# A change to a kernel

A Trainium2 kernel in raw Bass. Each change is traced through the code before it is run; then its result is given, and at the end why.

## The inputs

The reference program's inputs, by name, type and shape:

~~~text
x: float32 [32, 512, 56, 56]
L0_conv_fc_w: float32 [32, 512]
L0_conv_abn_g: float32 [32]
L0_conv_abn_b: float32 [32]
L0_conv_abn_m: float32 [32]
L0_conv_abn_v: float32 [32]
L0_conv_ch_w: float32 [512, 32]
L0_conv_ch_b: float32 [512]
L0_conv_fl_w: float32 [512, 32]
L0_conv_fl_b: float32 [512]
L0_conv_kn_w: float32 [4, 32]
L0_conv_kn_b: float32 [4]
L0_conv_weight: float32 [4, 512, 512]
L0_conv_bn_g: float32 [512]
L0_conv_bn_b: float32 [512]
L0_conv_bn_m: float32 [512]
L0_conv_bn_v: float32 [512]
~~~

## The kernel

This version passes the check below.

~~~python
import concourse.bass as bass
from concourse import mybir
from contextlib import ExitStack
P = 128
GROUP = 16
HIDDEN = 32
KERNELS = 4
CHUNKS = 7
RING = 2 * CHUNKS
BANKS = 7
HEAD_PADDING = 12
X_SCALE = 256.0
W_TOP = 2.0 ** 15
GN_EPS = 1e-5
BN_EPS = 1e-5
def columns(ct):
    sizes = [("fc", ct * HIDDEN), ("heads", (2 * ct + KERNELS) * (HIDDEN + 1)),
             ("bn_v", ct), ("abn_v", HIDDEN), ("abn_g", HIDDEN), ("abn_b", HIDDEN), ("abn_m", HIDDEN),
             ("bn_g", ct), ("bn_b", ct), ("bn_m", ct), ("ident", P)]
    at, where = 0, {}
    for name, n in sizes:
        where[name] = (at, at + n)
        at += n
    return where, at
class Turn:
    def __init__(self, engine, i):
        self.engine, self.i, self.known = engine, i, {}
    def at(self, per_turn, c):
        if isinstance(self.i, int):
            return self.i * per_turn + c
        if per_turn not in self.known:
            self.known[per_turn] = self.engine.snap(self.i * per_turn)
        return self.known[per_turn] + c
def build(nc, x, wt, par, out):
    f32, f16 = mybir.dt.float32, mybir.dt.float16
    ALU, ACT, AX = mybir.AluOpType, mybir.ActivationFunctionType, mybir.AxisListType
    B, C, HW = x.shape
    CT = C // P
    COLS = HW // CHUNKS
    TURNS = B // 2
    HEADS = 2 * CT + KERNELS
    where, n_par = columns(CT)
    x_d = x.rearrange("b (t p) n -> b p t n", p=P)
    out_d = out.rearrange("b (t p) n -> b p t n", p=P)
    ctx = ExitStack()
    with ctx:
        def sb(name, shape, dt=f32):
            return ctx.enter_context(nc.sbuf_tensor(name, shape, dt))
        def sem(name):
            return ctx.enter_context(nc.semaphore(name))
        xs = sb("x_ring", [P, 2, CT, HW])
        xn = sb("x_norm", [P, 2, CT, COLS])
        xhi = sb("x_hi", [P, 2, CT, COLS], f16)
        xlo = sb("x_lo", [P, 2, CT, COLS], f16)
        y = sb("y", [P, 2, CT, COLS])
        w = sb("weight", [P, CT, KERNELS, CT, P])
        mix = sb("mixed_weight", [P, CT, CT, P])
        whi = sb("w_hi", [P, 2, CT, CT, P], f16)
        wlo = sb("w_lo", [P, 2, CT, CT, P], f16)
        pa = sb("params", [P, n_par])
        ones = sb("ones", [P, P])
        bst = sb("chunk_stats", [P, 2, CT, CHUNKS, 6])
        SQ = 32
        mv = sb("mean_var", [P, SQ // 2, 2])
        turned = sb("turned_mean_var", [P, SQ])
        group_sum = sb("group_sums", [P, 2, SQ // GROUP])
        back = sb("group_mean_rows", [P, 2, SQ // GROUP, GROUP])
        away = sb("turned_deviation", [P, SQ])
        spread = sb("turned_spread", [P, SQ])
        grouped = sb("group_mean_var", [P, 2, SQ // 2, 2])
        gm = sb("group_mean", [P, CT])
        dev = sb("mean_deviation", [P, CT])
        ve = sb("var_eps", [P, CT])
        ln = sb("ln_var", [P, CT])
        r0 = sb("rstd_guess", [P, CT])
        tmp = sb("newton", [P, CT])
        rstd = sb("rstd", [P, CT])
        nscale = sb("norm_scale", [P, 2, CT])
        nbias = sb("norm_bias", [P, 2, CT])
        pooled = sb("pooled", [P, CT])
        fcp = sb("fc_pooled", [P, CT, HIDDEN])
        padding = sb("padding", [P, HEAD_PADDING])
        fcs = sb("fc_sums", [P, HIDDEN])
        hid = sb("hidden", [P, HIDDEN + 1])
        prod = sb("head_products", [P, HEADS, HIDDEN + 1])
        fca = sb("fc_scaled", [P, CT, HIDDEN])
        hbias = sb("hidden_bias", [P, HIDDEN])
        z = sb("logits", [P, HEADS])
        kmax = sb("kernel_max", [P, 1])
        ez = sb("exp_logits", [P, HEADS])
        sig = sb("sigmoids", [P, 2 * CT])
        ksum = sb("kernel_sum", [P, 1])
        katt = sb("kernel_att", [P, KERNELS])
        catt = sb("channel_att_scaled", [P, CT])
        oscale = sb("out_scale", [P, 2, CT])
        V36 = CT + HIDDEN
        v_all = sb("bn_vars", [P, V36])
        ln_all = sb("bn_ln", [P, V36])
        r_all = sb("bn_guess", [P, V36])
        t_all = sb("bn_newton", [P, V36])
        rs_all = sb("bn_rstd", [P, V36])
        inv = sb("bn_scale", [P, CT])
        arow = sb("abn_scale", [P, HIDDEN])
        obias = sb("out_bias", [P, CT])
        wsum = sb("weight_abs_sums", [P, CT])
        wsum1 = sb("weight_abs_sum", [P, 1])
        wtop = sb("weight_top", [1, 1])
        wall = sb("weight_top_all", [P, 1])
        wscale = sb("weight_scale", [P, 1])
        acc = [ctx.enter_context(nc.psum_tensor(f"product_{k}", [P, 512], f32)) for k in range(BANKS)]
        small = ctx.enter_context(nc.psum_tensor("small", [P, 512], f32))
        hid_p = small[:, 256:256 + HIDDEN]
        top_row, top_all = small[0:1, 64:64 + P], small[:, 200:201]
        BLOCK_W = KERNELS * CT * P
        xn_free = xn[:, :, :, :].rearrange("p a t n -> p (a t n)")[:, 0:BLOCK_W]
        xhi0 = whi[:, 1].rearrange("p o t c -> p (o t c)")[:, 0:CT * COLS].rearrange("p (t n) -> p t n", t=CT)
        xlo0 = wlo[:, 1].rearrange("p o t c -> p (o t c)")[:, 0:CT * COLS].rearrange("p (t n) -> p t n", t=CT)
        xn0 = y[:, 1]
        awake = ones[:, :].bitcast(f16)
        def by_block(tile):
            return tile[:, :, :, :].rearrange("p o t c -> p o (t c)")
        def p_(name):
            return pa[:, where[name][0]:where[name][1]]
        def ring(slot):
            u, n = divmod(slot, CHUNKS)
            return xs[:, u, :, n * COLS:(n + 1) * COLS]
        params_in = sem("params_in")
        weight_in = [sem(f"weight_in_{o}") for o in range(CT)]
        piece_in = [sem(f"piece_in_{j}") for j in range(4 * CT)]
        tile_stats = sem("tile_stats")
        chunk_in = [sem(f"chunk_in_{k}") for k in range(RING)]
        chunk_out = [sem(f"chunk_out_{k}") for k in range(RING)]
        order = sem("vector_order")
        stats_done = sem("stats_done")
        wsum_ready = sem("wsum_ready")
        catt_ready = sem("catt_ready")
        oscale_ready = sem("oscale_ready")
        first_w_ready = sem("first_w_ready")
        wtop_ready = sem("wtop_ready")
        const_ready = sem("const_ready")
        means_ready = sem("means_ready")
        mv_clear = sem("mv_clear")
        var_ready = sem("var_ready")
        norm_ready = sem("norm_ready")
        pooled_ready = sem("pooled_ready")
        logits_ready = sem("logits_ready")
        att_ready = sem("att_ready")
        mix_ready = sem("mix_ready")
        first_mix_ready = sem("first_mix_ready")
        wlo_ready = sem("wlo_ready")
        lo_ready = sem("lo_ready")
        add_done = sem("add_done")
        ln_ready = sem("ln_ready")
        guess_ready = sem("guess_ready")
        exp_ready = sem("exp_ready")
        mix0_ready = sem("mix0_ready")
        whi_ready = sem("whi_ready")
        abs_done = sem("abs_done")
        first_whi_ready = sem("first_whi_ready")
        xn_ready = sem("xn_ready")
        first_xn_ready = sem("first_xn_ready")
        hi_ready = sem("hi_ready")
        evac_done = sem("evac_done")
        bn_order = sem("bn_order")
        bn_vars_ready = sem("bn_vars_ready")
        bn_guess_ready = sem("bn_guess_ready")
        bn_ready = sem("bn_ready")
        fca_ready = sem("fca_ready")
        xn0_ready = sem("xn0_ready")
        first_hi_ready = sem("first_hi_ready")
        first_mix0_ready = sem("first_mix0_ready")
        residual_in = sem("residual_in")
        tail_biased = sem("tail_biased")
        tail_done = [sem(f"tail_done_{t}") for t in range(CT)]
        tail_out = [sem(f"tail_out_{t}") for t in range(CT)]
        mm_done = sem("mm_done")
        top_moved = sem("top_moved")
        hid_done = sem("hid_done")
        block = ctx.enter_context(nc.Block())
        NORM_AHEAD, SPLIT_AHEAD = 2, 1
        EARLY_ADDS = CHUNKS
        PIECES = [(0, 0, 1), (0, 1, 3), (0, 3, 5), (0, 5, 7), (1, 0, 2), (1, 2, 4), (1, 4, 6), (1, 6, 7),
                  (2, 0, 1), (2, 1, 3), (2, 3, 5), (2, 5, 7), (3, 0, 2), (3, 2, 4), (3, 4, 6), (3, 6, 7)]
        @block.sync
        def _(sp):
            def load(b, slot):
                n = slot % CHUNKS
                sp.dma_start(ring(slot), x_d[b, :, :, n * COLS:(n + 1) * COLS]).then_inc(chunk_in[slot], 16)
            for j, (t, n, end) in enumerate(PIECES):
                cols = slice(n * COLS, end * COLS)
                sp.dma_start(xs[:, 0, t, cols], x_d[0, :, t, cols]).then_inc(piece_in[j], 16)
            sp.dma_start(pa[:, :], par).then_inc(params_in, 16)
            for o in range(CT):
                sp.dma_start(w[:, o], wt[:, o]).then_inc(weight_in[o], 16)
            for slot in range(CHUNKS, RING):
                load(1, slot)
            def refill(s):
                if s < 2:
                    sp.wait_ge(first_hi_ready, CT * (s + 1))
                if s == 0:
                    sp.wait_ge(xn0_ready, CT)
                elif s == 1:
                    sp.wait_ge(first_xn_ready, 1)
                else:
                    sp.wait_ge(xn_ready, s + 1)
                load(2, s)
            def product_alone(s):
                sp.wait_ge(evac_done, BANKS + CT * (s + 1))
                sp.dma_start(out_d[0, :, :, s * COLS:(s + 1) * COLS], y[:, s % 2]).then_inc(chunk_out[s], 16)
            def first_half():
                refill(0)
                refill(1)
                refill(2)
                product_alone(0)
                product_alone(1)
                for s in range(3, CHUNKS):
                    refill(s)
                    product_alone(s - 1)
                product_alone(CHUNKS - 1)
            def body(i, last, first=False):
                turn = Turn(sp, i)
                if first:
                    first_half()
                for s in range(EARLY_ADDS if first else 0, RING - 1 if last else RING):
                    n = s % CHUNKS
                    b = 2 * i + s // CHUNKS
                    sp.wait_ge(add_done, turn.at(2 * RING, 4 + 2 * (s + 1)))
                    sp.dma_start(out_d[b, :, :, n * COLS:(n + 1) * COLS], ring(s)).then_inc(chunk_out[s], 16)
                    if not last:
                        sp.wait_ge(chunk_out[s], turn.at(16, 16))
                        load(b + 2, s)
            body(0, False, True)
            with sp.Fori(1, TURNS - 1) as i:
                body(i, False)
            body(TURNS - 1, True)
            for t in range(CT):
                sp.wait_ge(tail_done[t], 1)
                sp.dma_start(out_d[B - 1, :, t, (CHUNKS - 1) * COLS:], ring(RING - 1)[:, t]).then_inc(tail_out[t], 16)
            for s in range(RING):
                sp.wait_ge(chunk_out[s], 16 * (TURNS if s < RING - 1 else TURNS - 1))
            for t in range(CT):
                sp.wait_ge(tail_out[t], 16)
        @block.scalar
        def _(act):
            def norm(turn, f, t, fresh=False):
                u = f // CHUNKS % 2
                if t == 0:
                    act.wait_ge(norm_ready, turn.at(2, f // CHUNKS + 1))
                    if not fresh:
                        act.wait_ge(lo_ready, turn.at(RING, f - 1))
                ins = nc.scalar.activation(xn[:, f % 2, t], ring(f % RING)[:, t], ACT.Identity,
                                           bias=nbias[:, u, t:t + 1], scale=nscale[:, u, t:t + 1])
                if t == CT - 1:
                    ins.then_inc(xn_ready, 1)
            def split(turn, f):
                act.wait_ge(xn_ready, turn.at(RING, f + 1))
                nc.scalar.activation(xhi[:, f % 2], xn[:, f % 2], ACT.Copy).then_inc(hi_ready, 1)
            def evacuate(turn, s, t, first):
                k = 4 * s + t
                u = s // CHUNKS
                act.wait_ge(mm_done, turn.at(4 * RING, k + 1))
                if first and s < 2 + EARLY_ADDS:
                    if s >= 2 and t == 0:
                        act.wait_ge(chunk_out[s - 2], 16)
                elif t % 2 == 0:
                    act.wait_ge(add_done, turn.at(2 * RING, 2 * s + t // 2 + 1))
                nc.scalar.activation(y[:, s % 2, t], acc[k % BANKS][:, 0:COLS], ACT.Identity,
                                     bias=obias[:, t:t + 1], scale=oscale[:, u, t:t + 1]).then_inc(evac_done, 1)
            def guess(turn, b):
                act.wait_ge(var_ready, turn.at(2, b + 1))
                nc.scalar.activation(ln[:, :], ve[:, :], ACT.Ln).then_inc(ln_ready, 1)
                act.wait_ge(ln_ready, turn.at(2, b + 2))
                nc.scalar.activation(r0[:, :], ln[:, :], ACT.Exp, scale=-0.5).then_inc(guess_ready, 1)
            def exponentials(turn, b):
                act.wait_ge(logits_ready, turn.at(2, b + 1))
                nc.scalar.activation(ez[:, :], z[:, :], ACT.Exp, scale=-1.0).then_inc(exp_ready, 1)
            def first_mix(turn, b):
                act.wait_ge(att_ready, turn.at(2, b + 1))
                if b or not isinstance(turn.i, int):
                    act.wait_ge(wlo_ready, turn.at(2, b))
                nc.scalar.activation(by_block(mix), w[:, :, 0].rearrange("p o t c -> p o (t c)"), ACT.Copy,
                                     scale=katt[:, 0:1]).then_inc(mix0_ready, 1)
            def split_weight(turn, b):
                act.wait_ge(mix_ready, turn.at(2, b))
                for t in range(CT):
                    nc.scalar.activation(whi[:, b % 2, :, t], mix[:, :, t], ACT.Copy,
                                         scale=catt[:, t:t + 1]).then_inc(whi_ready, 1)
            def top(o):
                act.wait_ge(weight_in[o], 16)
                if o:
                    act.wait_ge(abs_done, o)
                nc.scalar.activation(xn_free, w[:, o].rearrange("p k t c -> p (k t c)"), ACT.Abs,
                                     accum_out=wsum[:, o:o + 1]).then_inc(abs_done, 1)
            def first_hi(s, t):
                if s == 0 and t == 0:
                    act.wait_ge(norm_ready, 1)
                nc.scalar.activation(xhi0[:, t] if s == 0 else xhi[:, 1, t], ring(s)[:, t], ACT.Identity,
                                     bias=nbias[:, 0, t:t + 1], scale=nscale[:, 0, t:t + 1]).then_inc(first_hi_ready, 1)
            def mix_first(o):
                if o == 2:
                    act.wait_ge(att_ready, 1)
                nc.scalar.activation(mix[:, o], w[:, o, 0], ACT.Copy,
                                     scale=katt[:, 0:1]).then_inc(first_mix0_ready, 1)
            def weight_hi(o):
                if o == 0:
                    act.wait_ge(catt_ready, 1)
                act.wait_ge(first_mix_ready, o + 1)
                for t in range(CT):
                    nc.scalar.activation(whi[:, 0, o, t], mix[:, o, t], ACT.Copy,
                                         scale=catt[:, t:t + 1]).then_inc(first_whi_ready, 1)
            act.preload_act_table_set("natural_log_exp_and_others")
            act.sem_inc(evac_done, BANKS)
            act.sem_inc(ln_ready, 1)
            act.sem_inc(guess_ready, 1)
            act.sem_inc(whi_ready, CT)
            act.sem_inc(mix0_ready, 1)
            act.sem_inc(xn_ready, 2)
            act.sem_inc(hi_ready, 2)
            start = Turn(act, 0)
            act.wait_ge(bn_vars_ready, 1)
            nc.scalar.activation(ln_all[:, :], v_all[:, :], ACT.Ln).then_inc(bn_guess_ready, 1)
            act.wait_ge(bn_guess_ready, 1)
            nc.scalar.activation(r_all[:, :], ln_all[:, :], ACT.Exp, scale=-0.5).then_inc(bn_guess_ready, 1)
            guess(start, 0)
            top(0)
            top(1)
            first_hi(0, 0)
            exponentials(start, 0)
            top(2)
            top(3)
            first_hi(0, 1)
            first_hi(0, 2)
            first_hi(0, 3)
            weight_hi(0)
            mix_first(2)
            weight_hi(1)
            for t in range(CT):
                first_hi(1, t)
            mix_first(3)
            weight_hi(2)
            weight_hi(3)
            for t in range(CT):
                norm(start, 2, t, True)
            split(start, 2)
            act.wait_ge(oscale_ready, 1)
            def body(i, last, first=False):
                turn = Turn(act, i)
                early = {"guess": (3, 3), "exp": (4, 2), "mix": (4, 2), "split": (5, 3)}
                usual = {"guess": (3, 0), "exp": (4, 0), "mix": (4, 1), "split": (5, 2)}
                for s in range(RING):
                    n, b = s % CHUNKS, s // CHUNKS + 1
                    prepare = not (last and b == 2)
                    at = early if first and b == 1 else usual
                    for t in range(CT):
                        if t == 0 and not (first and s < 2) and not (last and s + SPLIT_AHEAD >= RING):
                            split(turn, s + SPLIT_AHEAD)
                        if not (last and s == RING - 1):
                            evacuate(turn, s, t, first)
                        if last and s == RING - 2:
                            nc.scalar.activation(ring(s + 1)[:, t], ring(s + 1)[:, t], ACT.Identity,
                                                 bias=obias[:, t:t + 1]).then_inc(tail_biased, 1)
                        if not (first and s == 0) and not (last and s + NORM_AHEAD >= RING):
                            norm(turn, s + NORM_AHEAD, t)
                        if prepare:
                            if (n, t) == at["guess"]:
                                guess(turn, b)
                            if (n, t) == at["exp"]:
                                exponentials(turn, b)
                            if (n, t) == at["mix"]:
                                first_mix(turn, b)
                            if (n, t) == at["split"]:
                                split_weight(turn, b)
            body(0, False, True)
            with act.Fori(1, TURNS - 1) as i:
                body(i, False)
            body(TURNS - 1, True)
        @block.vector
        def _(dve):
            done = [0]
            def step(ins):
                done[0] += 1
                ins.then_inc(order, 1)
            def after(turn, younger=0):
                dve.wait_ge(order, turn.at(2 * STEPS, done[0] - younger))
            STEPS = 28 + CT
            def stats(turn, f, t):
                if t == 0:
                    loads_before = f // RING + (1 if f % RING >= CHUNKS else 0)
                    dve.wait_ge(chunk_in[f % RING], turn.at(16, 16 * loads_before))
                ins = nc.vector.bn_stats(bst[:, f // CHUNKS % 2, t, f % CHUNKS], ring(f % RING)[:, t])
                if t == CT - 1:
                    ins.then_inc(stats_done, 1)
            def piece_stats(j):
                t, n, end = PIECES[j]
                dve.wait_ge(piece_in[j], 16)
                for n in range(n, end):
                    ins = nc.vector.bn_stats(bst[:, 0, t, n], ring(n)[:, t])
                    if t == CT - 1:
                        ins.then_inc(stats_done, 1)
                    elif n == CHUNKS - 1:
                        ins.then_inc(tile_stats, 1)
                if end < CHUNKS:
                    return
                if t == CT - 1:
                    stats_complete(start, 0)
                else:
                    dve.wait_ge(tile_stats, t + 1)
                    if t == 0:
                        dve.wait_ge(mv_clear, 2)
                ins = nc.vector.bn_aggr(mv[:, t], bst[:, 0, t].rearrange("p c k -> p (c k)"))
                if t == CT - 1:
                    ins.then_inc(means_ready, 1)
            def split(turn, f):
                dve.wait_ge(hi_ready, turn.at(RING, f + 1))
                nc.vector.tensor_tensor(xlo[:, f % 2], xn[:, f % 2], xhi[:, f % 2], ALU.subtract).then_inc(lo_ready, 1)
            def add(turn, s, half):
                dve.wait_ge(evac_done, turn.at(4 * RING, BANKS + 4 * s + 2 * half + 2))
                two = slice(2 * half, 2 * half + 2)
                nc.vector.tensor_tensor(ring(s)[:, two], ring(s)[:, two], y[:, s % 2, two], ALU.add).then_inc(add_done, 1)
            def newton(turn, r, guess_, v, t):
                step(nc.vector.tensor_tensor(t, guess_, guess_, ALU.mult))
                after(turn)
                step(nc.vector.tensor_tensor(t, t, v, ALU.mult))
                after(turn)
                step(nc.vector.tensor_scalar(t, t, -0.5, 1.5, ALU.mult, ALU.add))
                after(turn)
                step(nc.vector.tensor_tensor(r, guess_, t, ALU.mult))
                after(turn)
            def stats_complete(turn, b):
                dve.wait_ge(stats_done, turn.at(RING, CHUNKS * (b + 1)))
            def channel_means(turn, b):
                for t in range(CT):
                    ins = nc.vector.bn_aggr(mv[:, t], bst[:, b % 2, t].rearrange("p c k -> p (c k)"))
                ins.then_inc(means_ready, 1)
            def halves(tile):
                return tile.rearrange("p (g c) -> p g c", c=GROUP)
            def group_mean(turn, b):
                dve.wait_ge(means_ready, turn.at(2, b + 1))
                step(nc.vector.transpose(turned[:, :], mv[:, :, :].rearrange("p t k -> p (t k)")))
                after(turn)
                step(nc.vector.reduce_sum(group_sum[:, 0], halves(turned[:, :]), AX.X))
                after(turn)
                step(nc.vector.tensor_scalar(back[:, 0], group_sum[:, 0].unsqueeze(2).to_broadcast([P, SQ // GROUP, GROUP]),
                                             1.0 / GROUP, None, ALU.mult))
                after(turn)
            def group_var(turn, b):
                step(nc.vector.tensor_tensor(away[:, :], turned[:, :], back[:, 0].rearrange("p g c -> p (g c)"), ALU.subtract))
                after(turn)
                step(nc.vector.tensor_tensor(spread[:, :], away[:, :], away[:, :], ALU.mult))
                after(turn)
                step(nc.vector.reduce_sum(group_sum[:, 1], halves(spread[:, :]), AX.X))
                after(turn)
                step(nc.vector.tensor_scalar(back[:, 1], group_sum[:, 1].unsqueeze(2).to_broadcast([P, SQ // GROUP, GROUP]),
                                             1.0 / GROUP, None, ALU.mult))
                after(turn)
                step(nc.vector.transpose(grouped[:, :, :, :].rearrange("p j t k -> p (j t k)"),
                                         back[:, :, :, :].rearrange("p j g c -> p (j g c)")))
                after(turn)
                nc.vector.scalar_tensor_tensor(out=ve[:, :], in0=grouped[:, 0, 0:CT, 1], scalar=GN_EPS,
                                               in1=grouped[:, 1, 0:CT, 0], op0=ALU.add,
                                               op1=ALU.add).then_inc(var_ready, 1)
                step(nc.vector.tensor_tensor(dev[:, :], mv[:, 0:CT, 0], grouped[:, 0, 0:CT, 0], ALU.subtract))
                step(nc.vector.tensor_copy(gm[:, :], grouped[:, 0, 0:CT, 0]))
            def norms(turn, b):
                u = b % 2
                dve.wait_ge(guess_ready, turn.at(2, b + 2))
                newton(turn, rstd[:, :], r0[:, :], ve[:, :], tmp[:, :])
                step(nc.vector.tensor_tensor(pooled[:, :], dev[:, :], rstd[:, :], ALU.mult))
                step(nc.vector.tensor_scalar(nscale[:, u], rstd[:, :], X_SCALE, None, ALU.mult))
                after(turn, 1)
                step(nc.vector.tensor_tensor(fcp[:, :, :], fca[:, :, :],
                                             pooled[:, :].unsqueeze(2).to_broadcast([P, CT, HIDDEN]), ALU.mult))
                after(turn)
                nc.vector.tensor_reduce(fcs[:, :], fcp[:, :, :].rearrange("p t a -> p a t"), AX.X,
                                        ALU.add).then_inc(pooled_ready, 1)
                nc.vector.scalar_tensor_tensor(out=nbias[:, u], in0=gm[:, :], scalar=-1.0, in1=nscale[:, u],
                                               op0=ALU.mult, op1=ALU.mult).then_inc(norm_ready, 1)
            def logits(turn, b):
                dve.wait_ge(hid_done, turn.at(2, b + 1))
                step(nc.vector.tensor_tensor(hid[:, 0:HIDDEN], hid_p, hbias[:, :], ALU.add))
                after(turn)
                step(nc.vector.scalar_tensor_tensor(out=prod[:, :, :],
                                                    in0=hid[:, :].unsqueeze(1).to_broadcast([P, HEADS, HIDDEN + 1]),
                                                    scalar=0.0, in1=p_("heads").rearrange("p (j a) -> p j a", a=HIDDEN + 1),
                                                    op0=ALU.max, op1=ALU.mult))
                after(turn)
                step(nc.vector.tensor_reduce(z[:, :], prod[:, :, :], AX.X, ALU.add))
                after(turn)
                step(nc.vector.reduce_max(kmax[:, :], z[:, 2 * CT:HEADS], AX.X))
                after(turn)
                nc.vector.tensor_scalar(z[:, 2 * CT:HEADS], z[:, 2 * CT:HEADS], kmax[:, 0:1], -1.0,
                                        ALU.subtract, ALU.mult).then_inc(logits_ready, 1)
            def attentions(turn, b):
                dve.wait_ge(exp_ready, turn.at(2, b + 1))
                step(nc.vector.reduce_sum(ksum[:, :], ez[:, 2 * CT:HEADS], AX.X))
                step(nc.vector.tensor_scalar(sig[:, :], ez[:, 0:2 * CT], 1.0, None, ALU.add))
                after(turn, 1)
                step(nc.vector.reciprocal(ksum[:, :], ksum[:, :]))
                after(turn, 1)
                step(nc.vector.reciprocal(sig[:, :], sig[:, :]))
                after(turn, 1)
                nc.vector.tensor_scalar(katt[:, :], ez[:, 2 * CT:HEADS], ksum[:, 0:1], None,
                                        ALU.mult).then_inc(att_ready, 1)
            def scaled_attentions(turn, b):
                after(turn)
                step(nc.vector.tensor_tensor(oscale[:, b % 2], sig[:, CT:2 * CT], inv[:, :], ALU.mult))
                return nc.vector.tensor_scalar(catt[:, :], sig[:, 0:CT], wscale[:, 0:1], None, ALU.mult)
            def mix_kernel(turn, b, k):
                if k == 1:
                    dve.wait_ge(att_ready, turn.at(2, b + 1))
                    dve.wait_ge(mix0_ready, turn.at(2, b + 1))
                else:
                    after(turn)
                ins = nc.vector.scalar_tensor_tensor(out=by_block(mix), in0=w[:, :, k].rearrange("p o t c -> p o (t c)"),
                                                     scalar=katt[:, k:k + 1], in1=by_block(mix),
                                                     op0=ALU.mult, op1=ALU.add)
                if k == KERNELS - 1:
                    ins.then_inc(mix_ready, 1)
                else:
                    step(ins)
            def split_weight(turn, b, t):
                if t == 0:
                    dve.wait_ge(mix_ready, turn.at(2, b))
                dve.wait_ge(whi_ready, turn.at(2 * CT, CT * b + t + 1))
                ins = nc.vector.scalar_tensor_tensor(out=wlo[:, b % 2, :, t], in0=mix[:, :, t], scalar=catt[:, t:t + 1],
                                                     in1=whi[:, b % 2, :, t], op0=ALU.mult, op1=ALU.subtract)
                if t == CT - 1:
                    ins.then_inc(wlo_ready, 1)
                else:
                    step(ins)
            start = Turn(dve, 0)
            dve.sem_inc(add_done, 4 + 2 * EARLY_ADDS)
            for k in range(HEAD_PADDING):
                nc.vector.memset(padding[:, k:k + 1], 0.0)
            nc.vector.memset(mv[:, :, :], 0.0).then_inc(mv_clear, 1)
            nc.vector.memset(hid[:, HIDDEN:HIDDEN + 1], 1.0).then_inc(mv_clear, 1)
            nc.vector.memset(ones[:, :], 1.0).then_inc(const_ready, 1)
            for j in range(len(PIECES)):
                piece_stats(j)
            group_mean(start, 0)
            group_var(start, 0)
            dve.wait_ge(fca_ready, 1)
            norms(start, 0)
            def add_kernel(o, k):
                if k == 1 and o > 1:
                    dve.wait_ge(first_mix0_ready, o - 1)
                else:
                    after(start)
                ins = nc.vector.scalar_tensor_tensor(out=mix[:, o], in0=w[:, o, k], scalar=katt[:, k:k + 1],
                                                     in1=mix[:, o], op0=ALU.mult, op1=ALU.add)
                if k == KERNELS - 1:
                    ins.then_inc(first_mix_ready, 1)
                else:
                    step(ins)
            def first_split(o):
                dve.wait_ge(first_mix_ready, o + 1)
                for t in range(CT):
                    dve.wait_ge(first_whi_ready, CT * o + t + 1)
                    nc.vector.scalar_tensor_tensor(out=wlo[:, 0, o, t], in0=mix[:, o, t], scalar=catt[:, t:t + 1],
                                                   in1=whi[:, 0, o, t],
                                                   op0=ALU.mult, op1=ALU.subtract).then_inc(first_w_ready, 1)
            def first_norm(t):
                if t == 0:
                    dve.wait_ge(norm_ready, 1)
                nc.vector.tensor_scalar(xn0[:, t], ring(0)[:, t], nscale[:, 0, t:t + 1], nbias[:, 0, t:t + 1],
                                        ALU.mult, ALU.add).then_inc(xn0_ready, 1)
            dve.wait_ge(bn_ready, 1)
            first_norm(0)
            logits(start, 0)
            attentions(start, 0)
            dve.wait_ge(att_ready, 1)
            for o in (0, 1):
                dve.wait_ge(weight_in[o], 16)
                step(nc.vector.tensor_scalar(mix[:, o], w[:, o, 0], katt[:, 0:1], None, ALU.mult))
                if o == 0:
                    for k in range(1, KERNELS):
                        add_kernel(0, k)
            dve.wait_ge(abs_done, CT)
            nc.vector.reduce_sum(wsum1[:, :], wsum[:, :], AX.X).then_inc(wsum_ready, 1)
            add_kernel(1, 1)
            dve.wait_ge(top_moved, 1)
            nc.vector.reduce_max(wtop[:, :], top_row, AX.X).then_inc(wtop_ready, 1)
            first_norm(1)
            dve.wait_ge(top_moved, 2)
            step(nc.vector.tensor_scalar(wall[:, :], top_all, 1e-30, None, ALU.max))
            after(start)
            step(nc.vector.reciprocal(wscale[:, :], wall[:, :]))
            after(start)
            nc.vector.tensor_scalar(catt[:, :], sig[:, 0:CT], wscale[:, 0:1], W_TOP, ALU.mult,
                                    ALU.mult).then_inc(catt_ready, 1)
            add_kernel(1, 2)
            add_kernel(1, 3)
            dve.wait_ge(catt_ready, 1)
            first_split(0)
            step(nc.vector.tensor_scalar(wscale[:, :], wscale[:, :], W_TOP, None, ALU.mult))
            dve.wait_ge(weight_in[2], 16)
            add_kernel(2, 1)
            first_split(1)
            add_kernel(2, 2)
            add_kernel(2, 3)
            dve.wait_ge(weight_in[3], 16)
            add_kernel(3, 1)
            add_kernel(3, 2)
            add_kernel(3, 3)
            first_norm(2)
            first_norm(3)
            first_split(2)
            dve.wait_ge(xn0_ready, CT)
            dve.wait_ge(first_hi_ready, CT)
            nc.vector.tensor_tensor(xlo0, xn0, xhi0, ALU.subtract).then_inc(lo_ready, 1)
            first_split(3)
            step(nc.vector.tensor_scalar(inv[:, :], inv[:, :], wall[:, 0:1], 1.0 / (W_TOP * X_SCALE), ALU.mult, ALU.mult))
            after(start)
            nc.vector.tensor_tensor(oscale[:, 0], sig[:, CT:2 * CT], inv[:, :], ALU.mult).then_inc(oscale_ready, 1)
            dve.wait_ge(first_hi_ready, 2 * CT)
            dve.wait_ge(first_xn_ready, 1)
            nc.vector.tensor_tensor(xlo[:, 1], xn[:, 1], xhi[:, 1], ALU.subtract).then_inc(lo_ready, 1)
            dve.sem_inc(wlo_ready, 1)
            split(start, 2)
            before = done[0]
            def stats_at(s, t):
                u, n = divmod(s, CHUNKS)
                near, far = CHUNKS * (u + 1), CHUNKS * (u + 2)
                whole = {(0, 0): near + 3, (0, 2): near + 4, (1, 0): near + 5, (1, 3): near + 6,
                         (2, 2): far, (4, 0): far + 1, (6, 2): far + 2}
                return [(whole[n, t], tile) for tile in range(CT)] if (n, t) in whole else []
            def first_stats_at(s, t):
                whole = {(0, 0): 7, (0, 1): 8, (0, 2): 9, (0, 3): 10, (2, 2): 11, (2, 3): 12, (3, 0): 13,
                         (3, 2): 14, (5, 0): 15, (6, 2): 16}
                return [(whole[s, t], tile) for tile in range(CT)] if (s, t) in whole else []
            def body(i, last, first=False):
                turn = Turn(dve, i)
                done[0] = before
                early = {"means": (3, 1), "mean": (3, 1), "var": (3, 1), "norms": (4, 0), "logits": (4, 2),
                         "att": (4, 3), "mix": [(5, 0), (5, 1), (5, 2)], "split": {(6, 0): (0, 1, 2, 3)}}
                usual = {"means": (2, 0), "mean": (2, 1), "var": (3, 0), "norms": (3, 1), "logits": (3, 3),
                         "att": (4, 1), "mix": [(4, 2), (5, 0), (5, 1)], "split": {(5, 3): (0, 1), (6, 0): (2, 3)}}
                for s in range(RING):
                    n, b = s % CHUNKS, s // CHUNKS + 1
                    prepare = not (last and b == 2)
                    at = early if first and b == 1 else usual
                    for t in range(CT):
                        if (n, t) == (2, 0) and prepare and at is usual:
                            stats_complete(turn, b)
                        if t == 0 and s and not (first and s - 1 < EARLY_ADDS):
                            add(turn, s - 1, 1)
                        for f, tile in (first_stats_at if first and s < CHUNKS else stats_at)(s, t):
                            if not (last and f >= RING):
                                stats(turn, f, tile)
                        if prepare and (n, t) == at["norms"]:
                            norms(turn, b)
                        if prepare and (n, t) == at["att"]:
                            attentions(turn, b)
                            step(scaled_attentions(turn, b))
                        if t == 1 and not (first and s < 2) and not (last and s + SPLIT_AHEAD >= RING):
                            split(turn, s + SPLIT_AHEAD)
                        if t == 2 and not (first and s < EARLY_ADDS) and not (last and s == RING - 1):
                            add(turn, s, 0)
                        if prepare:
                            if (n, t) == at["means"]:
                                if at is early:
                                    stats_complete(turn, b)
                                channel_means(turn, b)
                            if (n, t) == at["mean"]:
                                group_mean(turn, b)
                            if (n, t) == at["var"]:
                                group_var(turn, b)
                            if (n, t) == at["logits"]:
                                logits(turn, b)
                            if (n, t) in at["mix"]:
                                mix_kernel(turn, b, 1 + at["mix"].index((n, t)))
                            if (n, t) in at["split"]:
                                for j in at["split"][n, t]:
                                    split_weight(turn, b, j)
                    if s == CHUNKS - 1:
                        assert done[0] - before == STEPS, done[0] - before
                if not last:
                    add(turn, RING - 1, 1)
                    return
                for t in range(CT):
                    k = CT * (RING - 1) + t
                    dve.wait_ge(tail_biased, t + 1)
                    dve.wait_ge(mm_done, turn.at(4 * RING, k + 1))
                    nc.vector.scalar_tensor_tensor(out=ring(RING - 1)[:, t], in0=acc[k % BANKS][:, 0:COLS],
                                                   scalar=oscale[:, 1, t:t + 1], in1=ring(RING - 1)[:, t],
                                                   op0=ALU.mult, op1=ALU.add).then_inc(tail_done[t], 1)
            body(0, False, True)
            with dve.Fori(1, TURNS - 1) as i:
                body(i, False)
            body(TURNS - 1, True)
        @block.gpsimd
        def _(pool):
            done = [0]
            def step(ins):
                done[0] += 1
                ins.then_inc(bn_order, 1)
            def after():
                pool.wait_ge(bn_order, done[0])
            pool.wait_ge(params_in, 16)
            nc.gpsimd.tensor_scalar(v_all[:, :], pa[:, where["bn_v"][0]:where["abn_v"][1]], BN_EPS, None,
                                    ALU.add).then_inc(bn_vars_ready, 1)
            pool.wait_ge(bn_guess_ready, 2)
            step(nc.gpsimd.tensor_tensor(t_all[:, :], r_all[:, :], r_all[:, :], ALU.mult))
            after()
            step(nc.gpsimd.tensor_tensor(t_all[:, :], t_all[:, :], v_all[:, :], ALU.mult))
            after()
            step(nc.gpsimd.tensor_scalar(t_all[:, :], t_all[:, :], -0.5, 1.5, ALU.mult, ALU.add))
            after()
            step(nc.gpsimd.tensor_tensor(rs_all[:, :], r_all[:, :], t_all[:, :], ALU.mult))
            after()
            step(nc.gpsimd.tensor_tensor(arow[:, :], p_("abn_g"), rs_all[:, CT:V36], ALU.mult))
            step(nc.gpsimd.tensor_tensor(inv[:, :], p_("bn_g"), rs_all[:, 0:CT], ALU.mult))
            after()
            nc.gpsimd.tensor_tensor(fca[:, :, :], p_("fc").rearrange("p (t a) -> p t a", t=CT),
                                    arow[:, :].unsqueeze(1).to_broadcast([P, CT, HIDDEN]), ALU.mult).then_inc(fca_ready, 1)
            step(nc.gpsimd.tensor_tensor(hbias[:, :], p_("abn_m"), arow[:, :], ALU.mult))
            step(nc.gpsimd.tensor_tensor(obias[:, :], p_("bn_m"), inv[:, :], ALU.mult))
            after()
            step(nc.gpsimd.tensor_tensor(hbias[:, :], p_("abn_b"), hbias[:, :], ALU.subtract))
            after()
            nc.gpsimd.tensor_tensor(obias[:, :], p_("bn_b"), obias[:, :], ALU.subtract).then_inc(bn_ready, 1)
            pool.wait_ge(norm_ready, 1)
            pool.wait_ge(abs_done, CT)
            pool.wait_ge(catt_ready, 1)
            for t in range(CT):
                ins = nc.gpsimd.tensor_scalar(xn[:, 1, t], ring(1)[:, t], nscale[:, 0, t:t + 1], nbias[:, 0, t:t + 1],
                                              ALU.mult, ALU.add)
            ins.then_inc(first_xn_ready, 1)
            def residual(s):
                cols = slice(s * COLS, (s + 1) * COLS)
                pool.wait_ge(chunk_out[s], 16)
                pool.dma_start(out_d[0, :, :, cols], x_d[0, :, :, cols], accum_op=ALU.add).then_inc(residual_in, 16)
            for s in range(EARLY_ADDS):
                residual(s)
            pool.wait_ge(residual_in, 16 * EARLY_ADDS)
        @block.tensor
        def _(pe):
            def hidden(turn, b):
                pe.wait_ge(pooled_ready, turn.at(2, b + 1))
                nc.tensor.matmul(hid_p, ones[:, :], fcs[:, :], start=True, stop=True).then_inc(hid_done, 1)
            start = Turn(pe, 0)
            pe.wait_ge(params_in, 16)
            pe.wait_ge(const_ready, 1)
            hidden(start, 0)
            def keep_awake(n):
                for _ in range(n):
                    nc.tensor.matmul(acc[BANKS - 1][:, 0:2 * P], awake[:, 0:P], awake[:, :], start=True, stop=True)
            keep_awake(40)
            pe.wait_ge(wsum_ready, 1)
            nc.tensor.matmul(top_row, wsum1[:, 0:1], p_("ident"), start=True, stop=True).then_inc(top_moved, 1)
            keep_awake(5)
            pe.wait_ge(wtop_ready, 1)
            nc.tensor.matmul(top_all, ones[0:1, :], wtop[0:1, 0:1], start=True, stop=True).then_inc(top_moved, 1)
            keep_awake(9)
            def product(turn, s, o):
                k = 4 * s + o
                u = s // CHUNKS
                if o == 0:
                    if s % CHUNKS == 0:
                        pe.wait_ge(wlo_ready, turn.at(2, u + 1))
                    pe.wait_ge(lo_ready, turn.at(RING, s + 1))
                pe.wait_ge(evac_done, turn.at(4 * RING, k + 1))
                bank = acc[k % BANKS][:, 0:COLS]
                for t in range(CT):
                    hi, lo = xhi[:, s % 2, t], xlo[:, s % 2, t]
                    nc.tensor.matmul(bank, whi[:, u, o, t], hi, start=(t == 0), stop=False)
                    nc.tensor.matmul(bank, whi[:, u, o, t], lo, start=False, stop=False)
                    ins = nc.tensor.matmul(bank, wlo[:, u, o, t], hi, start=False, stop=(t == CT - 1))
                ins.then_inc(mm_done, 1)
            def first_bank(s, o):
                return acc[(CT * s + o) % BANKS][:, 0:COLS]
            def first_high(s, o, t):
                if t == 0:
                    pe.wait_ge(evac_done, CT * s + o + 1)
                hi = xhi0[:, t] if s == 0 else xhi[:, 1, t]
                pe.wait_ge(first_hi_ready, CT * s + t + 1)
                pe.wait_ge(first_whi_ready, CT * o + t + 1)
                nc.tensor.matmul(first_bank(s, o), whi[:, 0, o, t], hi, start=(t == 0), stop=False)
            def first_weight_low(s, o, t):
                hi = xhi0[:, t] if s == 0 else xhi[:, 1, t]
                pe.wait_ge(first_w_ready, CT * o + t + 1)
                nc.tensor.matmul(first_bank(s, o), wlo[:, 0, o, t], hi, start=False, stop=False)
            def first_low(s, o):
                lo = xlo0 if s == 0 else xlo[:, 1]
                pe.wait_ge(lo_ready, s + 1)
                for t in range(CT):
                    ins = nc.tensor.matmul(first_bank(s, o), whi[:, 0, o, t], lo[:, t], start=False, stop=(t == CT - 1))
                ins.then_inc(mm_done, 1)
            def first_products():
                for o in (0, 1):
                    for t in range(CT):
                        first_high(0, o, t)
                    for t in range(CT):
                        first_weight_low(0, o, t)
                for t in range(CT):
                    for o in (0, 1):
                        first_high(1, o, t)
                        first_weight_low(1, o, t)
                for s in (0, 1):
                    for t in range(CT):
                        first_high(s, 2, t)
                for s in (0, 1):
                    for t in range(CT):
                        first_weight_low(s, 2, t)
                for t in range(CT):
                    first_high(0, 3, t)
                first_low(0, 0)
                for t in range(CT):
                    first_weight_low(0, 3, t)
                for o in range(1, CT):
                    first_low(0, o)
                for o in range(CT - 1):
                    first_low(1, o)
                for t in range(CT):
                    first_high(1, CT - 1, t)
                    first_weight_low(1, CT - 1, t)
                first_low(1, CT - 1)
            def body(i, last, first=False):
                turn = Turn(pe, i)
                if first:
                    first_products()
                for s in range(2 if first else 0, RING):
                    n, b = s % CHUNKS, s // CHUNKS + 1
                    prepare = not (last and b == 2)
                    for o in range(CT):
                        product(turn, s, o)
                        if prepare and (n, o) == ((4, 1) if first and b == 1 else (3, 2)):
                            hidden(turn, b)
            body(0, False, True)
            with pe.Fori(1, TURNS - 1) as i:
                body(i, False)
            body(TURNS - 1, True)
def kernel(x, L0_conv_fc_w, L0_conv_abn_g, L0_conv_abn_b, L0_conv_abn_m, L0_conv_abn_v, L0_conv_ch_w, L0_conv_ch_b,
           L0_conv_fl_w, L0_conv_fl_b, L0_conv_kn_w, L0_conv_kn_b, L0_conv_weight, L0_conv_bn_g, L0_conv_bn_b,
           L0_conv_bn_m, L0_conv_bn_v):
    import numpy as np
    import concourse.bacc as bacc
    from concourse.bass_utils import run_bass_kernel_spmd
    x = np.asarray(x)
    B, C, H, W = x.shape
    CT = C // P
    where, n_par = columns(CT)
    f = np.float32
    par = np.zeros((P, n_par), f)
    def put(name, a):
        a = np.asarray(a)
        lo, hi = where[name]
        par[:, lo:hi] = a.reshape(-1, hi - lo)
    def by_channel(a):
        a = np.asarray(a)
        return np.swapaxes(a.reshape(CT, P, *a.shape[1:]), 0, 1)
    def everywhere(a):
        a = np.asarray(a)
        return np.broadcast_to(a, (P, *a.shape))
    put("fc", by_channel(np.asarray(L0_conv_fc_w).T))
    heads = np.concatenate([by_channel(L0_conv_ch_w), by_channel(L0_conv_fl_w), everywhere(L0_conv_kn_w)], 1)
    biases = np.concatenate([by_channel(L0_conv_ch_b), by_channel(L0_conv_fl_b), everywhere(L0_conv_kn_b)], 1)
    put("heads", np.concatenate([heads, biases[:, :, None]], 2))
    for name, a in (("g", L0_conv_abn_g), ("b", L0_conv_abn_b), ("m", L0_conv_abn_m), ("v", L0_conv_abn_v)):
        put("abn_" + name, everywhere(a))
    for name, a in (("g", L0_conv_bn_g), ("b", L0_conv_bn_b), ("m", L0_conv_bn_m), ("v", L0_conv_bn_v)):
        put("bn_" + name, by_channel(a))
    put("ident", np.eye(P, dtype=f))
    wt = np.asarray(L0_conv_weight).reshape(KERNELS, CT, P, CT, P)
    wt = np.ascontiguousarray(wt.transpose(4, 1, 0, 3, 2))
    nc = bacc.Bacc("TRN2", target_bir_lowering=False, num_devices=1)
    arrays = {"x": np.ascontiguousarray(x.reshape(B, C, H * W)), "wt": wt, "par": par}
    args = [nc.dram_tensor(n, a.shape, mybir.dt.from_np(a.dtype), kind="ExternalInput").ap() for n, a in arrays.items()]
    out = nc.dram_tensor("out", (B, C, H * W), mybir.dt.float32, kind="ExternalOutput").ap()
    build(nc, *args, out)
    r = run_bass_kernel_spmd(nc, [arrays], core_ids=[0])
    return r.results[0]["out"].reshape(B, C, H, W)
~~~

## The check

Each version is built for the chip and then run in the instruction-level simulator with its race detector on. The run must end, and the outputs must be finite and agree with the reference within bounds. A version can fail by a data race, a semaphore race, a deadlock, NaN or inf, wrong values, a read of memory that it has not written, or a refusal by the build. The simulator fills memory that was never written with NaN and refuses most reads of bytes that still belong to an earlier tile. The race detector takes semaphore waits and drains, with what follows from them, as order. Queue order serves between TensorE's matmuls and transposes, except in the row-tile case below; on another engine it does not order a compute instruction's write after an earlier compute instruction's read, whatever the distance. It also counts as data races, when nothing orders them, two engines on one PSUM bank and 32-partition quadrant, reads included; two matmuls from different row tiles of one tiling mode into one bank and quadrant; and two Pool instructions in which different Q7 cores both read or both write the same 16 partitions, the cores being counted from each operand's start partition. A wait on an engine's compute instruction covers its earlier compute instructions. Most reads of SBUF or PSUM bytes last written under another tensor's name are refused, padding included.

## Change 1, to the kernel above

~~~diff
--- before.py
+++ after.py
@@ -82,6 +82,7 @@
         padding = sb("padding", [P, HEAD_PADDING])
         fcs = sb("fc_sums", [P, HIDDEN])
         hid = sb("hidden", [P, HIDDEN + 1])
+        hidsum = sb("hidden_sum", [P, HIDDEN])
         prod = sb("head_products", [P, HEADS, HIDDEN + 1])
         fca = sb("fc_scaled", [P, CT, HIDDEN])
         hbias = sb("hidden_bias", [P, HIDDEN])
@@ -730,6 +731,8 @@
                 cols = slice(s * COLS, (s + 1) * COLS)
                 pool.wait_ge(chunk_out[s], 16)
                 pool.dma_start(out_d[0, :, :, cols], x_d[0, :, :, cols], accum_op=ALU.add).then_inc(residual_in, 16)
+            pool.wait_ge(pooled_ready, 1)
+            nc.gpsimd.partition_all_reduce(hidsum[:, :], fcs[:, :], P, bass.bass_isa.ReduceOp.add)
             for s in range(EARLY_ADDS):
                 residual(s)
             pool.wait_ge(residual_in, 16 * EARLY_ADDS)
~~~

### Trace

1. The diff, hunk by hunk.
 - Hunk 1 adds `hidsum = sb("hidden_sum", [P, HIDDEN])`: SBUF, 32 fp32, 128 bytes per partition.
 - Hunk 2, in the Pool block after `def residual(s)` and before its loop, adds `pool.wait_ge(pooled_ready, 1)` and a `partition_all_reduce` that reads `fcs[:, :]` and writes `hidsum[:, :]` over 128 channels. It carries no `then_inc`.

2. Space. Growth is 128 bytes per partition. That is small, so no sum is formed.

3. Operand legality. Both operands are SBUF, fp32, [128, 32]. The Trainium skill names reduction along partitions as GPSIMD work, and GPSIMD's ban concerns PSUM only. `hidsum` is only written, by this one instruction, and nothing reads it, so no unwritten byte reaches a consumer. The Trainium skill does not say how the builder spells `bass.bass_isa.ReduceOp.add`; no printed line speaks against it.

4. Can the added wait hang? `pooled_ready` is raised once per sample by the `tensor_reduce` in `norms`, and it is never cleared. Sample 0's raise comes from `norms(start, 0)`. Pool has by then passed `pool.wait_ge(norm_ready, 1)` and `pool.wait_ge(catt_ready, 1)`, both raised by DVE after that tensor_reduce was issued. The value is at least 1 without further help from Pool, so there is no deadlock. The increments all come from one DVE instruction site in sample order, and a threshold of 1 can only be met by the first of them. No semaphore race.

5. Is the read of `fcs` ordered after its write? The write is `nc.vector.tensor_reduce(fcs[:, :], ...).then_inc(pooled_ready, 1)`, and Pool waits for 1. The read-after-write side is closed by the new wait itself.

6. Is the read ordered before the next write of `fcs`? `fcs` is a single buffer with no `u` index, unlike `nscale[:, u]`. In the first body, `early` places `"norms": (4, 0)`, so `norms(turn, 1)` runs on DVE at s = 4 and rewrites `fcs`. Its waits are `dve.wait_ge(guess_ready, turn.at(2, b + 2))` with value 3, then the `order` waits inside `newton`, then `after(turn, 1)` and `after(turn)`. `guess_ready` comes from ACT, and `order` from DVE itself.

7. Could ACT, SP or PE bring knowledge of Pool's read to DVE?
 - Pool's signals after setup are `first_xn_ready`, raised by the `xn[:, 1, t]` instruction at t = 3 just before the new one, and `residual_in`.
 - `first_xn_ready` is awaited by DVE before `xlo[:, 1]` and by SP in `refill(1)`. It covers Pool instructions up to that tensor_scalar; the all-reduce is later, so it is not covered.
 - `residual_in` is raised by the DMAs issued after the all-reduce, and its only waiter is `pool.wait_ge(residual_in, 16 * EARLY_ADDS)`. No other engine learns of it.
 - `chunk_out` is raised by SP's DMAs and does not depend on Pool's later work.
 No path runs from the completion of the all-reduce to DVE.

8. How was the existing reader of `fcs` protected? PE reads it in `hidden` and raises `hid_done`; DVE waits `dve.wait_ge(hid_done, turn.at(2, b + 1))` in `logits`, before the following sample's `norms`. That wait covers PE's matmul. The Pool read has no counterpart, since the instruction has no increment.

9. Does distance in time help? The Pool read follows `catt_ready`, while the rewrite sits several chunks later, so the values probably land correctly in practice. The detector, however, takes order between two engines only from semaphore waits and drains, and the engines are otherwise independent. The write-after-read pair Pool read of `fcs` and DVE write of `fcs` at sample 1 is unordered on all 128 partitions. Later samples rewrite it too, from the same unordered position.

10. Neighbours on Pool. The instruction before writes `xn[:, 1, t]` and reads `ring(1)`, `nscale` and `nbias`; none overlaps `fcs` or `hidsum`. All operands start at partition 0. Those behind are DMA issues between `x_d` and `out_d`, also disjoint, and their `chunk_out[s]` gates are unchanged. Delay to Pool blocks nobody, as only Pool awaits `residual_in`.

11. Weighing. Build, liveness and values show no fault. The one finding is the unordered write-after-read on `fcs`, which holds on every schedule because no edge exists at all. The version is expected to be stopped by the race detector, at the `tensor_reduce` of `norms(turn, 1)` against the Pool reduction.

Verdict before the run: it fails with a data race (chance of passing: 5 in 100).

### Result

The version failed with a data race.

~~~text
RaceCondition: Single-core race (core 0)
WRITE(fc_sums) without proper synchronization with prior op READ(fc_sums) which is Pool instruction #23, but this WRITE is only synchronized with Pool instructions through #21.
Prior Instruction I-2765 :  PL PartitionAllReduce wait:S[pooled_ready]>=1 out=[dt.float32@hidden_sum_set:[[32, 128], [1, 32]]] in=[dt.float32@fc_sums_set:[[32, 128], [1, 32]]] isa_opcode=240 verify=True op_name=PartitionAllReduce _channels=128 _reduce_op=ReduceOp.add 
Current Instruction I-1792 : DVE TensorReduce wait:S[vector_order]>=56 out=[dt.float32@fc_sums_set:[[32, 128], [1, 32]]] in=[dt.float32@fc_pooled_set:[[128, 128], [1, 32], [32, 4]]] op=AluOpType.add axis=AxisListType.X  update:S[pooled_ready]++1
~~~

## Trying a fix

Steps 6 to 8 found it: READ(fc_sums) is Pool instruction #23, the PartitionAllReduce, while the rewriting TensorReduce waits only for vector_order>=56 and knows Pool through #21. The repair must carry the reduction's own completion to DVE before norms(turn, 1).

~~~diff
--- before.py
+++ after.py
@@ -178,4 +178,5 @@
         top_moved = sem("top_moved")
         hid_done = sem("hid_done")
+        hidsum_done = sem("hidsum_done")
         block = ctx.enter_context(nc.Block())
         NORM_AHEAD, SPLIT_AHEAD = 2, 1
@@ -619,4 +620,5 @@
             dve.sem_inc(wlo_ready, 1)
             split(start, 2)
+            dve.wait_ge(hidsum_done, 1)
             before = done[0]
             def stats_at(s, t):
@@ -733,5 +735,6 @@
                 pool.dma_start(out_d[0, :, :, cols], x_d[0, :, :, cols], accum_op=ALU.add).then_inc(residual_in, 16)
             pool.wait_ge(pooled_ready, 1)
-            nc.gpsimd.partition_all_reduce(hidsum[:, :], fcs[:, :], P, bass.bass_isa.ReduceOp.add)
+            nc.gpsimd.partition_all_reduce(hidsum[:, :], fcs[:, :], P,
+                                           bass.bass_isa.ReduceOp.add).then_inc(hidsum_done, 1)
             for s in range(EARLY_ADDS):
                 residual(s)
~~~

The reduction raises hidsum_done at completion, and DVE waits once before its first body, so every later rewrite of fcs follows the read. Pool's own gates norm_ready, catt_ready and pooled_ready are all raised by DVE earlier, and abs_done comes from ACT, so no cycle arises. Semaphores grow from 102 to 103. STEPS is untouched. The small remaining risk is that the builder of the reduction returns nothing that takes then_inc. Chance of passing: 92 in 100.

The patched version passed the check.

The run confirms that the build accepts `then_inc` on the reduction and that one wait before `before = done[0]` satisfies the detector; it was not run on a chip. The patch cures the fault and keeps the whole change. It orders somewhat more than the fault needs: only the rewrite of `fcs` in `norms(turn, 1)` needs the wait, yet the DVE work of the first body before it waits too. The same wait could stand just before that call of `norms` in the first body; this was not run.

## Why change 1 failed

The rule, from the check: between two engines the detector takes order only from semaphore waits and drains, with what follows from them. In the passing kernel PE alone reads `fcs` on another engine, and the `hid_done` wait in `logits` covers that read. On a chip the overlap is a real hazard in the Trainium skill's architecture overview, but only `hidsum` could be spoiled and nothing reads it, so the output would be unharmed (not run).

The trace in hindsight. Steps 6 to 8 decided it, and the patched version bears them out: it adds the path from the reduction to DVE that step 7 found missing, and passes. Step 9's "the values probably land correctly in practice" is a guess about timing that no run shows. The result settles step 3's open doubt: `bass.bass_isa.ReduceOp.add` built, since the message prints the instruction.

To carry over. When a change adds a compute reader on another engine to a single buffer that is rewritten per sample, check both sides: the wait for the write, and an increment on the read, or on a later compute instruction or a drain of its engine, that reaches the engine doing the next write.
